# Shorter start-up: first input load split by channel half, prologue work on Pool, Vector and Tensor reordered, low-part sums dropped for early batches

A Trainium2 kernel in raw Bass, reviewed for correctness before it was run.

## The reference

~~~python
import numpy as np
import jax
import jax.numpy as jnp
def _softmax(x, axis=-1):
    return jax.nn.softmax(x, axis=axis)
def _gelu(x):
    return jax.nn.gelu(x, approximate=True)
def _silu(x):
    return jax.nn.silu(x)
def _sigmoid(x):
    return jax.nn.sigmoid(x)
def _layernorm(x, axis=-1, eps=1e-05):
    m = jnp.mean(x, axis=axis, keepdims=True)
    v = jnp.var(x, axis=axis, keepdims=True)
    return (x - m) / jnp.sqrt(v + eps)
def _scatter_add(tgt, idx, src, axis=0):
    return tgt.at[idx].add(src)
def _segment_sum(src, seg, n):
    return jax.ops.segment_sum(src, seg, n)
kernel_name = 'mk_adj_preln_d1_adj_r2_421818'
def setup_inputs(seed: int=0):
    np.random.seed(seed)
    _w = jnp.asarray
    def _rec_inputs():
        import jax
        import jax.numpy as jnp
        _gk = jax.random.key(seed)
        x = 7.22e-05 + 1 * jax.random.normal(jax.random.fold_in(_gk, 1), (32, 256, 1024), jnp.float32)
        _w = (1.0 + jnp.arange(256, dtype=jnp.float32)) ** (-0.5)
        _w = _w / _w.mean()
        _pij = jnp.clip(0.015625 * _w[:, None] * _w[None, :], 0.0, 1.0)
        _a = jax.random.uniform(jax.random.fold_in(_gk, 2), (256, 256)) < _pij
        _a = jnp.logical_or(_a, jnp.swapaxes(_a, -1, -2))
        _a = jnp.logical_or(_a, jnp.eye(256, dtype=bool))
        _af = _a.astype(jnp.float32)
        _af = _af * jax.random.uniform(jax.random.fold_in(_gk, 3), (256, 256), jnp.float32, 0.05, 0.0885215)
        adj = _af
        return (x, adj)
    x, adj = _rec_inputs()
    def _L0_gnn_setup():
        import jax, jax.numpy as jnp
        import numpy as np
        B, S, N = (8, 256, 1024)
        HID = 256
        K = 8
        def _construct_adj(x, k):
            Bn, Sn, Nn = x.shape
            fv = x.mean(axis=1)
            nf = fv / jnp.linalg.norm(fv, axis=1, keepdims=True)
            sim = nf[:, :, None] * nf[:, None, :]
            kk = min(k, Nn - 1)
            _, idx = jax.lax.top_k(sim, kk + 1)
            idx = idx[..., 1:]
            b_ix = jnp.arange(Bn)[:, None, None]
            r_ix = jnp.arange(Nn)[None, :, None]
            adj = jnp.zeros((Bn, Nn, Nn), x.dtype).at[b_ix, r_ix, idx].set(1.0)
            adj = jnp.maximum(adj, jnp.swapaxes(adj, 1, 2))
            d = jnp.arange(Nn)
            adj = adj.at[:, d, d].set(1.0)
            return adj
        def _gc(x, adj, W, b):
            deg = adj.sum(axis=2, keepdims=True)
            deg = jnp.where(deg == 0, jnp.ones_like(deg), deg)
            h = x @ W.T + b
            return jnp.einsum('bij,bjh->bih', adj / deg, h)
        key = jax.random.key(seed)
        k0, k1, k2 = jax.random.split(key, 3)
        x = jax.random.normal(k0, (B, S, N), jnp.float32)
        W1 = jax.random.normal(k1, (HID, S), jnp.float32) * 0.02
        b1 = jnp.zeros((HID,), jnp.float32)
        W2 = jax.random.normal(k2, (S, HID), jnp.float32) * 0.02
        b2 = jnp.zeros((S,), jnp.float32)
        return {'x': x, 'W1': W1, 'b1': b1, 'W2': W2, 'b2': b2}
    _L0_gnn_all = _L0_gnn_setup()
    _L0_gnn_in = {k: v for k, v in _L0_gnn_all.items() if k in ('b1', 'b2')}
    del _L0_gnn_all
    return {'x': x, 'adj': adj, 'L0_gnn_b1': _L0_gnn_in['b1'], 'L0_gnn_b2': _L0_gnn_in['b2']}
def reference(x, adj, L0_gnn_b1, L0_gnn_b2):
    import jax
    import jax.numpy as jnp
    def _L0_gnn_ref(x, W1, b1, W2, b2):
        import jax, jax.numpy as jnp
        import numpy as np
        B, S, N = (8, 256, 1024)
        HID = 256
        K = 8
        def _construct_adj(x, k):
            Bn, Sn, Nn = x.shape
            fv = x.mean(axis=1)
            nf = fv / jnp.linalg.norm(fv, axis=1, keepdims=True)
            sim = nf[:, :, None] * nf[:, None, :]
            kk = min(k, Nn - 1)
            _, idx = jax.lax.top_k(sim, kk + 1)
            idx = idx[..., 1:]
            b_ix = jnp.arange(Bn)[:, None, None]
            r_ix = jnp.arange(Nn)[None, :, None]
            adj = jnp.zeros((Bn, Nn, Nn), x.dtype).at[b_ix, r_ix, idx].set(1.0)
            adj = jnp.maximum(adj, jnp.swapaxes(adj, 1, 2))
            d = jnp.arange(Nn)
            adj = adj.at[:, d, d].set(1.0)
            return adj
        def _gc(x, adj, W, b):
            deg = adj.sum(axis=2, keepdims=True)
            deg = jnp.where(deg == 0, jnp.ones_like(deg), deg)
            h = x @ W.T + b
            return jnp.einsum('bij,bjh->bih', adj / deg, h)
        adj = _construct_adj(x, K)
        xr = jnp.swapaxes(x, 1, 2)
        h = jax.nn.relu(_gc(xr, adj, W1, b1))
        h = _gc(h, adj, W2, b2)
        return jnp.swapaxes(h, 1, 2)
    h = jnp.maximum(_layernorm(x, axis=-1), 0.0)
    x = x + _L0_gnn_ref(h, adj, L0_gnn_b1, adj, L0_gnn_b2)
    return x
_drawn_inputs = setup_inputs
def setup_inputs(seed=0):
    import zlib
    import numpy as np
    out = dict(_drawn_inputs(seed))
    spreads = {'L0_gnn_b1': (0.0, 0.386), 'L0_gnn_b2': (0.0, 0.1)}
    factors = {}
    for name, (base, spread) in spreads.items():
        noise = np.random.default_rng([zlib.crc32(name.encode()), seed]).standard_normal(out[name].shape)
        drawn = base * np.exp(spread * noise) if base else spread * noise
        out[name] = jnp.asarray(drawn.astype(out[name].dtype))
    for name, factor in factors.items():
        out[name] = (out[name] * factor).astype(out[name].dtype)
    return out
~~~

## The kernel before

This version passed the check below.

~~~python
from contextlib import ExitStack
import numpy as np
import concourse.bass as bass
from concourse import mybir
ALU = mybir.AluOpType
ACT = mybir.ActivationFunctionType
AX = mybir.AxisListType
F32 = mybir.dt.float32
F32R = mybir.dt.float32r
U32 = mybir.dt.uint32
P = 128
TOP = 8
EPS = 1e-5
HALF = 512
XS = 8
HS = 4
class Step:
    def __init__(self, k, turn=0):
        self.k, self.turn = k, turn
    def has(self, off, batches):
        return not isinstance(self.turn, int) or 0 <= self.k + off < batches
    def val(self, per=1, off=0, plus=0):
        fixed = per * (self.k + off) + plus
        return fixed if isinstance(self.turn, int) else self.turn * (8 * per) + fixed
    def pair(self, off, per=1, plus=0):
        fixed = per * ((self.k + off) // 2) + plus
        return fixed if isinstance(self.turn, int) else self.turn * (4 * per) + fixed
    def round(self, off, plus=0):
        fixed = 16 * ((self.k + off) // XS) + plus
        return fixed if isinstance(self.turn, int) else self.turn * 16 + fixed
def gnn_kernel(nc, x, wT, b1, b2, ident_in, out):
    B, S, N = x.shape
    C = S // P
    T = N // P
    NH = N // HALF
    U = C * NH
    DEG = TOP + 1
    COLS = TOP + 2
    GEN_VEC = 11 + 5 * T
    LEAD, LOOP0, TURNS = 5, 2, (B - 8) // 8
    assert LOOP0 + 8 * TURNS - 1 + LEAD < B and B % 8 == 0
    def run_steps(eng, step):
        for k in range(-LEAD, LOOP0):
            step(Step(k))
        with eng.Fori(0, TURNS) as turn:
            for k in range(LOOP0, LOOP0 + 8):
                step(Step(k, turn))
        for k in range(LOOP0 + 8 * TURNS, B + 2):
            step(Step(k))
    with ExitStack() as ctx:
        def sb(name, shape, dt=F32):
            return ctx.enter_context(nc.sbuf_tensor(name, shape, dt))
        def shared(low, full, shape):
            at = nc.sbuf_base
            both = sb(low, shape, F32R), nc.alloc_sbuf_tensor_at(full, shape, F32, offset=at)
            assert nc.sbuf_base == at + 4 * int(np.prod(shape[1:]))
            return both
        def sem(name):
            return ctx.enter_context(nc.semaphore(name))
        def psum(name, cols):
            return ctx.enter_context(nc.psum_tensor(name, [P, cols], F32))
        ps_main = psum("ps_main", U * HALF)
        ps_fv = psum("ps_fv", N)
        ps_top = psum("ps_top", HALF)
        ps_c2 = psum("ps_c2", HALF)
        w_t = sb("w_t", [P, C, S])
        w_hi = sb("w_hi", [P, C, S], F32R)
        w_lo = sb("w_lo", [P, C, S], F32R)
        bias1 = sb("bias1", [P, C])
        bias2 = sb("bias2", [P, C])
        b1_ninth = sb("b1_ninth", [P, C, 2])
        b1_8ninth = sb("b1_8ninth", [P, C, 2])
        ident = sb("ident", [P, P])
        ones = sb("ones", [P, P])
        pick_f = sb("pick_f", [P, 2, P])
        pick_row = sb("pick_row", [P, 2, P], F32R)
        minus_half = sb("minus_half", [P, 2, C])
        x_sb = sb("x_sb", [P, XS, C, N])
        h_hi = sb("h_hi", [P, HS, C, N], F32R)
        h_lo, h_f = shared("h_lo", "h_f", [P, HS, C, N])
        lo_sum = sb("lo_sum", [P, 2, N], F32R)
        r_hi = sb("r_hi", [P, 2, C, N], F32R)
        r_lo, r_f = shared("r_lo", "r_f", [P, 2, C, N])
        stats = sb("stats", [P, 2, C, NH, 6])
        mv = sb("mv", [P, 4, C, 2])
        var_eps = sb("var_eps", [P, 2, C])
        rstd = sb("rstd", [P, 2, 2, C])
        mr = sb("mr", [P, 2, 2, C])
        neg_mr = sb("neg_mr", [P, 2, 2, C])
        top_h = sb("top_h", [P, HS, C, COLS])
        relu_bias = sb("relu_bias", [P, 2, C, 2])
        r8_raw = sb("r8_raw", [P, 2, C, 2])
        r8 = sb("r8", [P, 2, C, 2])
        r8_rest = sb("r8_rest", [P, 2, C, 2])
        relu_top = sb("relu_top", [P, C, TOP])
        top_sum = sb("top_sum", [P, 2, C])
        r_sum = sb("r_sum", [P, 2, C])
        r_rest = sb("r_rest", [P, C])
        rho = sb("rho", [P, 2, C])
        sim = sb("sim", [P, N + TOP])
        sim_rest = sb("sim_rest", [P, N + TOP])
        row_a = sb("row_a", [P, N])
        top1 = sb("top1", [P, TOP])
        drop1 = sb("drop1", [P, TOP])
        top8 = sb("top8", [P, TOP])
        found = sb("found", [P, TOP], U32)
        idx = sb("idx", [P, 2, TOP], U32)
        signs = sb("signs", [P, 2])
        flags = sb("flags", [P, B // 2])
        least_signs = sb("least_signs", [P, 1])
        least = sb("least", [P, 1], U32)
        fv_col = sb("fv_col", [P, T])
        consts_loaded = sem("consts_loaded")
        memsets_done = sem("memsets_done")
        consts_done = sem("consts_done")
        x_loaded = [sem(f"x_loaded{i}") for i in range(XS)]
        x_stored = [sem(f"x_stored{i}") for i in range(XS)]
        def last_extra(i):
            return 16 * (C - 1) if i == XS - 1 else 0
        names = """bn_done aggr_done coef_steps coef_ready h_made h_hi_ready h_lo_vec h_lo_pool lo_summed fv_ready fv_copied signed
        top_steps idx_ready gathered top_summed top_ready bias_ready r8_steps r8_ready rest_ready
        top_relued m1_done r_made fix_steps rho_ready scattered r_hi_ready r_lo_ready m2_done out_done
        flags_ready least_steps least_ready vec_fence pool_fence sp_fence
        g_x g_var g_std g_vec g_h g_fv g_pick g_turned g_rows g_deg g_mix g_hw g_hwc g_mixed g_relu g_result g_out
        g_stored""".split()
        q = {n: sem(n) for n in names}
        x_dram = x.rearrange("b (c p) n -> b p c n", p=P)
        out_dram = out.rearrange("b (c p) n -> b p c n", p=P)
        block = ctx.enter_context(nc.Block())
        gx, gh, gr = x_sb[:, 0], x_sb[:, 1], x_sb[:, 2]
        hw_t = x_sb[:, 3].rearrange("p c n -> p (c n)").rearrange("p (t s) -> p t s", t=T)
        pick = x_sb[:, XS - 4:XS].rearrange("p a c n -> p (a c) n")
        mix = h_f[:].rearrange("p a c n -> p (a c) n")
        marked = r_f[:, 0, 0]
        half_banks = [ps_fv[:, 0:HALF], ps_fv[:, HALF:2 * HALF], ps_top[:], ps_c2[:]]
        def load_least(eng):
            eng.wait_ge(q["least_ready"], 1)
            one = eng.value_load(least[0:1, 0:1], min_val=0, max_val=1)
            two = eng.value_load(least[1:2, 0:1], min_val=0, max_val=1)
            general = eng.alloc_register("general")
            eng.reg_mov(general, one + two)
            return general
        def general_sync(sp):
            for i in range(XS):
                sp.wait_ge(x_stored[i], 16 * (B // XS) + last_extra(i))
            with sp.If_ne(load_least(sp), 0):
                with sp.Fori(0, B) as b:
                    sp.dma_start(gx, x_dram[bass.ds(b, 1)].rearrange("b p c n -> p (b c) n")).then_inc(q["g_x"], 16)
                    sp.wait_ge(q["g_out"], b + 1)
                    sp.dma_start(out_dram[bass.ds(b, 1)].rearrange("b p c n -> p (b c) n"), gx
                                 ).then_inc(q["g_stored"], 16)
                    sp.wait_ge(q["g_stored"], 16 * b + 16)
                    sp.sem_inc(q["sp_fence"], 1)
        def general_pool(pool):
            with pool.If_ne(load_least(pool), 0):
                with pool.Fori(0, B) as b:
                    pool.wait_ge(q["g_var"], b + 1)
                    pool.sem_inc(q["pool_fence"], 1)
                    nc.gpsimd.tensor_tensor(rstd[:, 0, 0], var_eps[:, 0], minus_half[:, 0], ALU.pow
                                            ).then_inc(q["g_std"], 1)
        def general_vector(dve):
            with dve.If_ne(load_least(dve), 0):
                with dve.Fori(0, B) as b:
                    base = b * GEN_VEC
                    count = [0]
                    def step(ins):
                        count[0] += 1
                        ins.then_inc(q["g_vec"], 1)
                        dve.wait_ge(q["g_vec"], base + count[0])
                        dve.sem_inc(q["vec_fence"], 1)
                    dve.wait_ge(q["g_x"], 16 * b + 16)
                    for c in range(C):
                        for j in range(NH):
                            step(nc.vector.bn_stats(stats[:, 0, c, j, :], gx[:, c, j * HALF:(j + 1) * HALF]))
                    for c in range(C):
                        step(nc.vector.bn_aggr(mv[:, 0, c, :], stats[:, 0, c, :, :]))
                    nc.vector.tensor_scalar(var_eps[:, 0], mv[:, 0, :, 1], EPS, None, ALU.add
                                            ).then_inc(q["g_var"], 1)
                    dve.wait_ge(q["g_std"], b + 1)
                    for c in range(C):
                        step(nc.vector.tensor_scalar(gh[:, c, :], gx[:, c, :], mv[:, 0, c, 0:1],
                                                     rstd[:, 0, 0, c:c + 1], ALU.subtract, ALU.mult))
                    nc.vector.tensor_scalar(gh, gh, 0.0, None, ALU.max).then_inc(q["g_h"], 1)
                    dve.wait_ge(q["g_fv"], b + 1)
                    step(nc.vector.tensor_copy(row_a[:], ps_main[:, 0:N]))
                    step(nc.vector.tensor_copy(fv_col[:], ps_top[:, 0:T]))
                    for t in range(T):
                        step(nc.vector.tensor_scalar(sim[:, 0:N], row_a[:], fv_col[:, t:t + 1], None, ALU.mult))
                        step(nc.vector.max(top1[:], sim[:, 0:N]))
                        step(nc.vector.tensor_copy(drop1[:, 0:1], top1[:, 0:1]))
                        step(nc.vector.match_replace(out=sim_rest[:], in_to_replace=drop1[:], in_values=sim[:],
                                                     imm_value=-3.0))
                        step(nc.vector.max(top8[:], sim_rest[:, 0:N]))
                        nc.vector.match_replace(out=marked, in_to_replace=top8[:], in_values=sim_rest[:, 0:N],
                                                imm_value=1e30).then_inc(q["g_pick"], 1)
                        dve.wait_ge(q["g_pick"], b * 2 * T + 2 * t + 1)
                        nc.vector.tensor_scalar(pick[:, t, :], marked, 1e30, None, ALU.is_ge
                                                ).then_inc(q["g_pick"], 1)
                    dve.wait_ge(q["g_pick"], b * 2 * T + 2 * T)
                    for u in range(T):
                        dve.wait_ge(q["g_turned"], b * T + u + 1)
                        nc.vector.tensor_tensor(mix[:, u, :], pick[:, u, :], ps_main[:, 0:N], ALU.max
                                                ).then_inc(q["g_rows"], 1)
                        dve.wait_ge(q["g_rows"], b * 2 * T + 2 * u + 1)
                        diagonal = mix[:, u, u * P:(u + 1) * P]
                        nc.vector.tensor_tensor(diagonal, diagonal, ident[:], ALU.max).then_inc(q["g_rows"], 1)
                    dve.wait_ge(q["g_deg"], b + 1)
                    step(nc.vector.reciprocal(row_a[:], ps_fv[:, 0:N]))
                    for t in range(T):
                        nc.vector.tensor_tensor(mix[:, t, :], mix[:, t, :], row_a[:], ALU.mult
                                                ).then_inc(q["g_mix"], 1)
                    for layer in range(2):
                        dve.wait_ge(q["g_hw"], 2 * b + layer + 1)
                        nc.vector.tensor_copy(hw_t.rearrange("p t s -> p (t s)"), ps_main[:]).then_inc(q["g_hwc"], 1)
                        dve.wait_ge(q["g_mixed"], 2 * b + layer + 1)
                        for u in range(U):
                            c, at = u // NH, slice(u % NH * HALF, (u % NH + 1) * HALF)
                            if layer == 0:
                                nc.vector.tensor_scalar(gr[:, c, at], half_banks[u], bias1[:, c:c + 1], 0.0,
                                                        ALU.add, ALU.max).then_inc(q["g_relu"], 1)
                            else:
                                nc.vector.scalar_tensor_tensor(
                                    out=gx[:, c, at], in0=half_banks[u], scalar=bias2[:, c:c + 1], in1=gx[:, c, at],
                                    op0=ALU.add, op1=ALU.add).then_inc(q["g_result"], 1)
                    dve.wait_ge(q["g_result"], b * U + U)
                    dve.sem_inc(q["g_out"], 1)
                    assert count[0] == GEN_VEC
        def general_tensor(pe):
            with pe.If_ne(load_least(pe), 0):
                with pe.Fori(0, B) as b:
                    pe.wait_ge(q["g_h"], b + 1)
                    for nh in range(NH):
                        for c in range(C):
                            nc.tensor.matmul(ps_main[:, nh * HALF:(nh + 1) * HALF], ones[:],
                                             gh[:, c, nh * HALF:(nh + 1) * HALF], start=(c == 0), stop=(c == C - 1))
                    for t in range(T):
                        for c in range(C):
                            last = nc.tensor.matmul(ps_top[:, t:t + 1], gh[:, c, t * P:(t + 1) * P], ones[:, 0:1],
                                                    start=(c == 0), stop=(c == C - 1))
                    last.then_inc(q["g_fv"], 1)
                    pe.wait_ge(q["g_pick"], b * 2 * T + 2 * T)
                    for u in range(T):
                        if u > 0:
                            pe.wait_ge(q["g_rows"], b * 2 * T + 2 * u)
                        for t in range(T):
                            last = nc.tensor.transpose(ps_main[:, t * P:(t + 1) * P],
                                                       pick[:, t, u * P:(u + 1) * P], ident[:])
                        last.then_inc(q["g_turned"], 1)
                    pe.wait_ge(q["g_rows"], b * 2 * T + 2 * T)
                    for nh in range(NH):
                        for t in range(T):
                            last = nc.tensor.matmul(ps_fv[:, nh * HALF:(nh + 1) * HALF], ones[:],
                                                    mix[:, t, nh * HALF:(nh + 1) * HALF],
                                                    start=(t == 0), stop=(t == T - 1))
                    last.then_inc(q["g_deg"], 1)
                    pe.wait_ge(q["g_mix"], b * T + T)
                    for layer, y in ((0, gh), (1, gr)):
                        if layer == 1:
                            pe.wait_ge(q["g_relu"], U * b + U)
                        for t in range(T):
                            for c in range(C):
                                last = nc.tensor.matmul(ps_main[:, t * S:(t + 1) * S], y[:, c, t * P:(t + 1) * P],
                                                        w_t[:, c, :], start=(c == 0), stop=(c == C - 1))
                        last.then_inc(q["g_hw"], 1)
                        pe.wait_ge(q["g_hwc"], 2 * b + layer + 1)
                        for u in range(U):
                            m, nh = u // NH, u % NH
                            for t in range(T):
                                last = nc.tensor.matmul(half_banks[u], hw_t[:, t, m * P:(m + 1) * P],
                                                        mix[:, t, nh * HALF:(nh + 1) * HALF],
                                                        start=(t == 0), stop=(t == T - 1))
                        last.then_inc(q["g_mixed"], 1)
        @block.sync
        def _(sp):
            for i in range(2):
                sp.dma_start(x_sb[:, i], x_dram[i]).then_inc(x_loaded[i], 16)
            sp.dma_start(w_t[:], wT.rearrange("(c p) n -> p c n", p=P)).then_inc(consts_loaded, 16)
            sp.dma_start(bias1[:], b1).then_inc(consts_loaded, 16)
            sp.dma_start(bias2[:], b2).then_inc(consts_loaded, 16)
            sp.dma_start(ident[:], ident_in).then_inc(consts_loaded, 16)
            for i in range(2, XS):
                sp.dma_start(x_sb[:, i], x_dram[i]).then_inc(x_loaded[i], 16)
            with sp.Fori(1, B // XS) as turn:
                for i in range(XS):
                    sp.wait_ge(x_stored[i], turn * 16)
                    sp.dma_start(x_sb[:, i], x_dram[bass.ds(turn * XS + i, 1)].rearrange("b p c n -> p (b c) n")
                                 ).then_inc(x_loaded[i], 16)
            general_sync(sp)
        @block.scalar
        def _(act):
            def copy_sums(s):
                if s.has(1, B):
                    act.wait_ge(q["fv_ready"], s.pair(1, plus=1))
                    nc.scalar.activation(sim[0:2, 0:N], ps_fv[0:2, :], ACT.Copy).then_inc(q["fv_copied"], 1)
            def count_positive(s):
                if s.has(1, B):
                    g = (s.k + 1) // 2 % 2
                    act.wait_ge(q["fv_copied"], s.pair(1, plus=1))
                    nc.scalar.activation(row_a[0:2, :], sim[0:2, 0:N], ACT.Sign,
                                         accum_out=signs[0:2, g:g + 1]).then_inc(q["signed"], 1)
            def norm_h(s, c, off=3):
                if not s.has(off, B):
                    return
                bb = s.k + off
                if c == 0:
                    act.wait_ge(q["coef_ready"], s.pair(off - bb % 2, plus=1))
                nc.scalar.activation(h_f[:, bb % HS, c], x_sb[:, bb % XS, c], ACT.Relu,
                                     bias=neg_mr[:, bb // 2 % 2, bb % 2, c:c + 1],
                                     scale=rstd[:, bb // 2 % 2, bb % 2, c:c + 1],
                                     accum_out=top_h[:, bb % HS, c, COLS - 1:COLS]).then_inc(q["h_made"], 1)
            def high_h(s, c, off=3):
                if s.has(off, B):
                    bb = s.k + off
                    act.wait_ge(q["h_made"], s.val(C, off, c + 1))
                    nc.scalar.activation(h_hi[:, bb % HS, c], h_f[:, bb % HS, c], ACT.Copy
                                         ).then_inc(q["h_hi_ready"], 1)
            def relu_tops(s):
                if s.has(0, B):
                    g, e = s.k // 2 % 2, s.k % 2
                    act.wait_ge(q["bias_ready"], s.pair(-e, plus=1))
                    for m in range(C):
                        nc.scalar.activation(relu_top[:, m], ps_top[:, (2 * m + e) * COLS:(2 * m + e) * COLS + TOP],
                                             ACT.Relu, bias=relu_bias[:, g, m, e:e + 1], scale=1.0 / DEG ** 2,
                                             accum_out=top_sum[:, e, m:m + 1]).then_inc(q["top_relued"], 1)
            def store(s):
                if s.has(-2, B):
                    i = (s.k - 2) % XS
                    if s.k - 2 < B - 1:
                        act.wait_ge(q["out_done"], s.val(C, -2, C))
                        act.dma_start(out_at(s, -2), x_sb[:, i]).then_inc(x_stored[i], 16)
                    else:
                        for m in range(C):
                            act.wait_ge(q["out_done"], s.val(C, -2, m + 1))
                            act.dma_start(out_at(s, -2)[:, m], x_sb[:, i, m]).then_inc(x_stored[i], 16)
            def high_r(s, c):
                if s.has(0, B):
                    g, e = s.k // 2 % 2, s.k % 2
                    if c == 0:
                        act.wait_ge(q["scattered"], s.val(1, 0, 1))
                    nc.scalar.activation(r_hi[:, s.k % 2, c], r_f[:, e, c], ACT.Identity, bias=r8[:, g, c, e:e + 1], scale=1.0
                                         ).then_inc(q["r_hi_ready"], 1)
            def relu_half(s, m):
                if not s.has(0, B):
                    return
                g, e = s.k // 2 % 2, s.k % 2
                act.wait_ge(q["m1_done"], s.val(C, 0, m + 1))
                nc.scalar.activation(r_f[:, e, m], ps_main[:, m * N:(m + 1) * N], ACT.Relu,
                                     bias=relu_bias[:, g, m, e:e + 1], scale=1.0 / DEG ** 2,
                                     accum_out=r_sum[:, e, m:m + 1]).then_inc(q["r_made"], 1)
            def out_at(s, off):
                if isinstance(s.turn, int):
                    return out_dram[s.k + off]
                return out_dram[bass.ds(s.val(1, off), 1)].rearrange("b p c n -> p (b c) n")
            def step(s):
                if s.k <= 0:
                    if s.k % 2 == 1:
                        copy_sums(s)
                    for c in range(C):
                        norm_h(s, c)
                        high_h(s, c)
                    relu_tops(s)
                    relu_half(s, 0)
                    relu_half(s, 1)
                    if s.k % 2 == 1:
                        count_positive(s)
                    high_r(s, 0)
                    high_r(s, 1)
                elif s.k % 2 == 0:
                    relu_tops(s)
                    relu_half(s, 0)
                    relu_half(s, 1)
                    norm_h(s, 1)
                    store(s)
                    high_h(s, 1)
                    high_r(s, 0)
                    high_r(s, 1)
                else:
                    copy_sums(s)
                    norm_h(s, 0)
                    relu_tops(s)
                    relu_half(s, 0)
                    high_h(s, 0)
                    relu_half(s, 1)
                    norm_h(s, 1)
                    count_positive(s)
                    store(s)
                    high_h(s, 1)
                    norm_h(s, 0, 4)
                    high_h(s, 0, 4)
                    high_r(s, 0)
                    high_r(s, 1)
            run_steps(act, step)
            for i in range(XS):
                act.wait_ge(x_stored[i], 16 * (B // XS) + last_extra(i))
        @block.gpsimd
        def _(pool):
            def hold(s, name, value):
                pool.wait_ge(q[name], value)
                pool.sem_inc(q["pool_fence"], 1)
            def load_idx(e, g):
                return nc.values_load_multi_w_load_instructions(
                    idx[e:e + 1, g, :], engines=[mybir.EngineType.Pool], min_val=0, max_val=N - 1,
                    skip_runtime_bounds_check_because="idx is clamped to N - 1 and unsigned")[1]
            nc.gpsimd.memset(minus_half[:], -0.5).then_inc(q["pool_fence"], 1)
            pool.wait_ge(q["pool_fence"], 1)
            def low_h(s, c):
                if not s.has(3, B):
                    return
                bb = s.k + 3
                pool.wait_ge(q["h_hi_ready"], s.val(C, 3, c + 1))
                nc.gpsimd.tensor_tensor(h_lo[:, bb % HS, c], h_f[:, bb % HS, c], h_hi[:, bb % HS, c].bitcast(F32),
                                        ALU.subtract).then_inc(q["h_lo_pool"], 1)
            def sum_low(s):
                if s.k < -1 or not s.has(3, B):
                    return
                bb = s.k + 3
                pool.wait_ge(q["h_lo_vec"], s.val(1, 3, 1))
                pool.wait_ge(q["h_lo_pool"], s.val(1, 3, 1))
                if s.k >= 1:
                    pool.wait_ge(q["fv_ready"], s.pair(1 if s.k % 2 else 0, plus=1))
                nc.gpsimd.tensor_tensor(lo_sum[:, bb % 2, :], h_lo[:, bb % HS, 0].bitcast(F32),
                                        h_lo[:, bb % HS, 1].bitcast(F32), ALU.add).then_inc(q["lo_summed"], 1)
            def coefficients(s):
                if not s.has(4, B):
                    return
                j = (s.k + 4) // 2 % 2
                mv_pair = mv[:, (s.k + 4) % 4:(s.k + 4) % 4 + 2]
                hold(s, "aggr_done", s.pair(4, 2 * C, 2 * C))
                nc.gpsimd.tensor_scalar(var_eps[:], mv_pair[:, :, :, 1], EPS, None, ALU.add
                                        ).then_inc(q["coef_steps"], 1)
                hold(s, "coef_steps", s.pair(4, 3, 1))
                nc.gpsimd.tensor_tensor(rstd[:, j], var_eps[:], minus_half[:], ALU.pow
                                        ).then_inc(q["coef_steps"], 1)
                hold(s, "coef_steps", s.pair(4, 3, 2))
                nc.gpsimd.tensor_tensor(mr[:, j], mv_pair[:, :, :, 0], rstd[:, j], ALU.mult
                                        ).then_inc(q["coef_steps"], 1)
                hold(s, "coef_steps", s.pair(4, 3, 3))
                nc.gpsimd.tensor_scalar(neg_mr[:, j], mr[:, j], -1.0, None, ALU.mult
                                        ).then_inc(q["coef_ready"], 1)
            def gather(s):
                if not s.has(1, B):
                    return
                g = (s.k + 1) // 2 % 2
                hold(s, "idx_ready", s.pair(1, plus=1))
                for e in range(2):
                    sl = (s.k + 1 + e) % HS
                    for t, v in enumerate(load_idx(e, g)):
                        last = nc.gpsimd.tensor_tensor(
                            top_h[:, sl, :, t:t + 1], h_hi[:, sl, :, bass.ds(v, 1)].bitcast(F32),
                            h_lo[:, sl, :, bass.ds(v, 1)].bitcast(F32), ALU.add)
                last.then_inc(q["gathered"], 1)
            def scatter(s):
                if not s.has(0, B):
                    return
                nodes = load_idx(s.k % 2, s.k // 2 % 2)
                hold(s, "rho_ready", s.val(1, 0, 1))
                for v in nodes:
                    last = nc.gpsimd.tensor_copy(r_f[:, s.k % 2, :, bass.ds(v, 1)],
                                                 rho[:, s.k % 2, :].rearrange("p (c o) -> p c o", o=1))
                last.then_inc(q["scattered"], 1)
            def keep_flag(s):
                if not s.has(1, B):
                    return
                g = (s.k + 1) // 2 % 2
                hold(s, "signed", s.pair(1, plus=1))
                at = s.pair(1)
                spot = flags[0:2, at:at + 1] if isinstance(s.turn, int) else flags[0:2, bass.ds(at, 1)]
                nc.gpsimd.tensor_copy(spot, signs[0:2, g:g + 1]).then_inc(q["flags_ready"], 1)
            def step(s):
                if s.k % 2 == 0:
                    low_h(s, 0)
                    scatter(s)
                    sum_low(s)
                    coefficients(s)
                else:
                    gather(s)
                    scatter(s)
                    low_h(s, 1)
                    sum_low(s)
                    keep_flag(s)
            run_steps(pool, step)
            general_pool(pool)
        @block.vector
        def _(dve):
            def hold(name, value):
                dve.wait_ge(q[name], value)
                dve.sem_inc(q["vec_fence"], 1)
            def rows_top(s):
                if not s.has(1, B):
                    bn(s, 5, 0)
                    return
                g = (s.k + 1) // 2 % 2
                hold("fv_copied", s.pair(1, plus=1))
                nc.vector.max(top1[0:2], sim[0:2, 0:N]).then_inc(q["top_steps"], 1)
                bn(s, 5, 0, [0])
                hold("top_steps", s.pair(1, 5, 1))
                nc.vector.tensor_copy(drop1[0:2, 0:1], top1[0:2, 0:1]).then_inc(q["top_steps"], 1)
                hold("top_steps", s.pair(1, 5, 2))
                nc.vector.match_replace(out=sim_rest[0:2], in_to_replace=drop1[0:2], in_values=sim[0:2],
                                        imm_value=-3.0).then_inc(q["top_steps"], 1)
                bn(s, 5, 0, [1])
                hold("top_steps", s.pair(1, 5, 3))
                nc.vector.max(top8[0:2], sim_rest[0:2, 0:N]).then_inc(q["top_steps"], 1)
                hold("top_steps", s.pair(1, 5, 4))
                nc.vector.max_index(found[0:2], top8[0:2], sim_rest[0:2, 0:N]).then_inc(q["top_steps"], 1)
                hold("top_steps", s.pair(1, 5, 5))
                nc.vector.tensor_scalar(idx[0:2, g, :], found[0:2], N - 1, None, ALU.min).then_inc(q["idx_ready"], 1)
            def bn(s, off, c, halves=range(NH)):
                if not s.has(off, B):
                    return
                i, e = (s.k + off) % XS, (s.k + off) % 2
                dve.wait_ge(x_loaded[i], s.round(off, 16))
                for j in halves:
                    nc.vector.bn_stats(stats[:, e, c, j, :], x_sb[:, i, c, j * HALF:(j + 1) * HALF]
                                       ).then_inc(q["bn_done"], 1)
            def bn_end(s, off):
                if s.has(off, B):
                    hold("bn_done", s.val(C * NH, off, C * NH))
                    for c in range(C):
                        nc.vector.bn_aggr(mv[:, (s.k + off) % 4, c, :], stats[:, (s.k + off) % 2, c, :, :]
                                          ).then_inc(q["aggr_done"], 1)
            def fix(s):
                if not s.has(0, B):
                    return
                e, g = s.k % 2, s.k // 2 % 2
                dve.wait_ge(q["r_made"], s.val(C, 0, C))
                nc.vector.tensor_tensor(r_rest[:], r_sum[:, e, :], top_sum[:, e, :], ALU.subtract
                                        ).then_inc(q["fix_steps"], 1)
                dve.wait_ge(q["fix_steps"], s.val(1, 0, 1))
                dve.wait_ge(q["rest_ready"], s.pair(-1 if s.k % 2 else 0, plus=1))
                nc.vector.scalar_tensor_tensor(out=rho[:, e, :], in0=r_rest[:], scalar=DEG / N,
                                               in1=r8_rest[:, g, :, e], op0=ALU.mult, op1=ALU.add
                                               ).then_inc(q["rho_ready"], 1)
            def out_half(s, m):
                if not s.has(-1, B):
                    return
                i = (s.k - 1) % XS
                part = x_sb[:, i, m]
                dve.wait_ge(q["m2_done"], s.val(C, -1, m + 1))
                nc.vector.scalar_tensor_tensor(out=part, in0=ps_main[:, m * N:(m + 1) * N], scalar=bias2[:, m:m + 1],
                                               in1=part, op0=ALU.add, op1=ALU.add).then_inc(q["out_done"], 1)
            def low_h(s, c):
                if not s.has(3, B):
                    return
                bb = s.k + 3
                dve.wait_ge(q["h_hi_ready"], s.val(C, 3, c + 1))
                nc.vector.tensor_tensor(h_lo[:, bb % HS, c], h_f[:, bb % HS, c], h_hi[:, bb % HS, c].bitcast(F32),
                                        ALU.subtract).then_inc(q["h_lo_vec"], 1)
            def low_r(s, c):
                if not s.has(0, B):
                    return
                dve.wait_ge(q["r_hi_ready"], s.val(C, 0, c + 1))
                nc.vector.scalar_tensor_tensor(out=r_lo[:, s.k % 2, c], in0=r_f[:, s.k % 2, c],
                                               scalar=r8[:, s.k // 2 % 2, c, s.k % 2:s.k % 2 + 1],
                                               in1=r_hi[:, s.k % 2, c].bitcast(F32), op0=ALU.add, op1=ALU.subtract
                                               ).then_inc(q["r_lo_ready"], 1)
            def sum_top(s):
                if not s.has(1, B):
                    return
                sl = (s.k + 1) % HS
                dve.wait_ge(q["gathered"], s.pair(1, plus=1))
                nc.vector.tensor_reduce(top_h[:, sl:sl + 2, :, TOP], top_h[:, sl:sl + 2, :, 0:TOP], AX.X, ALU.add
                                        ).then_inc(q["top_summed"], 1)
            def small_vectors(s):
                if not s.has(1, B):
                    return
                g = (s.k + 1) // 2 % 2
                small = ps_top[:, 0:2 * C * COLS].rearrange("p (m e k) -> p m e k", m=C, e=2)
                dve.wait_ge(q["top_ready"], s.pair(1, plus=1))
                nc.vector.scalar_tensor_tensor(out=r8_raw[:, g], in0=small[:, :, :, TOP + 1], scalar=TOP / DEG / N,
                                               in1=b1_8ninth[:], op0=ALU.mult, op1=ALU.add).then_inc(q["r8_steps"], 1)
                nc.vector.scalar_tensor_tensor(out=relu_bias[:, g], in0=small[:, :, :, TOP], scalar=1.0 / DEG ** 2,
                                               in1=b1_ninth[:], op0=ALU.mult, op1=ALU.add
                                               ).then_inc(q["bias_ready"], 1)
                dve.wait_ge(q["r8_steps"], s.pair(1, 1, 1))
                nc.vector.tensor_scalar(r8[:, g], r8_raw[:, g], 0.0, None, ALU.max).then_inc(q["r8_ready"], 1)
                dve.wait_ge(q["r8_ready"], s.pair(1, plus=1))
                nc.vector.tensor_scalar(r8_rest[:, g], r8[:, g], DEG / N - 1.0, None, ALU.mult
                                        ).then_inc(q["rest_ready"], 1)
            nc.vector.memset(ones[:], 1.0).then_inc(memsets_done, 1)
            nc.vector.memset(sim[:, N:], -2.0).then_inc(memsets_done, 1)
            nc.vector.memset(drop1[:], -2.0).then_inc(memsets_done, 1)
            nc.vector.memset(pick_f[:], 0.0).then_inc(memsets_done, 1)
            dve.wait_ge(memsets_done, 4)
            for e in range(2):
                nc.vector.memset(pick_f[:, e, e:e + 1], 1.0).then_inc(memsets_done, 1)
            dve.wait_ge(memsets_done, 6)
            nc.vector.tensor_copy(pick_row[:], pick_f[:]).then_inc(consts_done, 1)
            def weight_parts():
                dve.wait_ge(consts_loaded, 64)
                nc.vector.tensor_copy(w_hi[:], w_t[:]).then_inc(consts_done, 1)
                dve.wait_ge(consts_done, 2)
                nc.vector.tensor_tensor(w_lo[:], w_t[:], w_hi[:].bitcast(F32), ALU.subtract).then_inc(consts_done, 1)
                for e in range(2):
                    nc.vector.tensor_scalar(b1_ninth[:, :, e], bias1[:], 1.0 / DEG, None, ALU.mult
                                            ).then_inc(consts_done, 1)
                    nc.vector.tensor_scalar(b1_8ninth[:, :, e], bias1[:], TOP / DEG, None, ALU.mult
                                            ).then_inc(consts_done, 1)
                dve.wait_ge(consts_done, 7)
            def step(s):
                if s.k <= 0 and s.k % 2 == 0:
                    low_h(s, 1)
                    bn(s, 5, 0)
                    bn(s, 5, 1)
                    bn_end(s, 5)
                    fix(s)
                    low_r(s, 0)
                    low_r(s, 1)
                elif s.k % 2 == 0:
                    bn(s, 5, 0)
                    bn(s, 5, 1)
                    bn_end(s, 5)
                    fix(s)
                    low_h(s, 1)
                    out_half(s, 0)
                    out_half(s, 1)
                    low_r(s, 0)
                    low_r(s, 1)
                else:
                    if s.k == -3:
                        weight_parts()
                    rows_top(s)
                    out_half(s, 0)
                    fix(s)
                    low_h(s, 0)
                    sum_top(s)
                    out_half(s, 1)
                    small_vectors(s)
                    bn(s, 5, 1)
                    bn_end(s, 5)
                    low_r(s, 0)
                    low_r(s, 1)
            run_steps(dve, step)
            dve.wait_ge(q["flags_ready"], B // 2)
            nc.vector.tensor_reduce(least_signs[0:2], flags[0:2], AX.X, ALU.min).then_inc(q["least_steps"], 1)
            dve.wait_ge(q["least_steps"], 1)
            nc.vector.tensor_scalar(least[0:2], least_signs[0:2], N - 0.5, None, ALU.is_lt
                                    ).then_inc(q["least_ready"], 1)
            general_vector(dve)
        @block.tensor
        def _(pe):
            def product(hi, lo, sem_done, before, ready=None, early=None):
                for m in range(C):
                    before(m)
                    for c in range(C):
                        if m == 0 and ready:
                            ready(c)
                        for w, y in ((w_lo, hi), (w_hi, lo), (w_hi, hi)):
                            for nh in range(NH):
                                u = m * NH + nh
                                end = c == C - 1 and w is w_hi and y is hi
                                mm = nc.tensor.matmul(ps_main[:, u * HALF:(u + 1) * HALF],
                                                      w[:, c, m * P:(m + 1) * P],
                                                      y[:, c, nh * HALF:(nh + 1) * HALF],
                                                      start=(c == 0 and w is w_lo), stop=end)
                                if end and nh == NH - 1:
                                    mm.then_inc(q[sem_done], 1)
                        if m == 0 and c == 0 and early:
                            early()
            def top_product(s, off):
                sl = (s.k + off) % HS
                pe.wait_ge(q["top_summed"], s.pair(off, plus=1))
                if s.k + off >= 2:
                    pe.wait_ge(q["top_relued"], s.val(C, off - 1, C))
                for m in range(C):
                    for c in range(C):
                        last = nc.tensor.matmul(ps_top[:, 2 * m * COLS:2 * (m + 1) * COLS],
                                                w_t[:, c, m * P:(m + 1) * P], top_h[:, sl:sl + 2, c, :],
                                                start=(c == 0), stop=(c == C - 1))
                last.then_inc(q["top_ready"], 1)
            pe.wait_ge(consts_loaded, 64)
            pe.wait_ge(consts_done, 7)
            def step(s):
                odd = s.k % 2 == 1
                loop = not isinstance(s.turn, int)
                def banks1(m):
                    if loop or s.k >= 2:
                        pe.wait_ge(q["out_done"], s.val(C, -2, m + 1))
                    elif s.k == 1:
                        pe.wait_ge(q["r_made"], s.val(C, -1, m + 1))
                if s.k == -1:
                    product(h_hi[:, 0], h_lo[:, 0], "m1_done", banks1)
                elif s.has(0, B) and (loop or s.k > 0):
                    sl = s.k % HS
                    product(h_hi[:, sl], h_lo[:, sl], "m1_done", banks1,
                            early=None if odd else lambda: top_product(s, 0))
                if s.has(-1, B):
                    def banks2(m):
                        if s.has(0, B):
                            pe.wait_ge(q["r_made"], s.val(C, 0, m + 1))
                        else:
                            pe.wait_ge(q["out_done"], s.val(C, -2, m + 1))
                    def parts2(c):
                        pe.wait_ge(q["r_lo_ready"], s.val(C, -1, c + 1))
                    product(r_hi[:, (s.k - 1) % 2], r_lo[:, (s.k - 1) % 2], "m2_done", banks2, parts2)
                if not odd and s.has(2, B):
                    if s.k + 2 >= 2:
                        pe.wait_ge(q["fv_copied"], s.pair(2))
                    else:
                        pe.wait_ge(q["h_lo_vec"], s.pair(2, 2, 2))
                        pe.wait_ge(q["h_lo_pool"], s.pair(2, 2, 2))
                    terms = []
                    for e in range(2):
                        sl = (s.k + 2 + e) % HS
                        if s.k + 2 >= 2:
                            terms += [(e, h_hi[:, sl, c]) for c in range(C)] + [(e, lo_sum[:, e])]
                        else:
                            terms += [(e, y[:, sl, c]) for c in range(C) for y in (h_lo, h_hi)]
                    for n, (e, y) in enumerate(terms):
                        if s.k + 2 >= 2 and n % (C + 1) == 0:
                            pe.wait_ge(q["h_hi_ready"], s.val(C, 2 + e, C))
                        if s.k + 2 >= 2 and n % (C + 1) == C:
                            pe.wait_ge(q["lo_summed"], s.val(1, 1 + e))
                        for nh in range(NH):
                            last = nc.tensor.matmul(ps_fv[:, nh * HALF:(nh + 1) * HALF], pick_row[:, e, :],
                                                    y[:, nh * HALF:(nh + 1) * HALF],
                                                    start=(n == 0), stop=(n == len(terms) - 1))
                    last.then_inc(q["fv_ready"], 1)
                if s.k == -1:
                    top_product(s, 1)
            run_steps(pe, step)
            general_tensor(pe)
def kernel(x, adj, L0_gnn_b1, L0_gnn_b2):
    import numpy as np
    import concourse.bacc as bacc
    from concourse.bass_utils import run_bass_kernel_spmd as run
    nc = bacc.Bacc("TRN2", target_bir_lowering=False, num_devices=1)
    arrays = {
        "x_in": np.ascontiguousarray(x),
        "w_t_in": np.ascontiguousarray(np.asarray(adj).T),
        "b1_in": np.ascontiguousarray(np.asarray(L0_gnn_b1).reshape(-1, P).T),
        "b2_in": np.ascontiguousarray(np.asarray(L0_gnn_b2).reshape(-1, P).T),
        "ident_in": np.eye(P, dtype=np.float32),
    }
    args = [nc.dram_tensor(k, a.shape, mybir.dt.from_np(a.dtype), kind="ExternalInput").ap() for k, a in arrays.items()]
    out = nc.dram_tensor("out", arrays["x_in"].shape, F32, kind="ExternalOutput").ap()
    gnn_kernel(nc, *args, out)
    r = run(nc, [arrays], core_ids=[0])
    return r.results[0]["out"]
~~~

## The change

The change shortens the pipeline's fill time. Batch 0 is loaded as two channel halves, so the Vector engine can start its statistics on the first half while the second is still arriving. In the prologue, Pool makes the low part of `h` before gathering, and Vector runs the top-k chain without interleaved statistics. The feature-sum matmuls of batches 0 to 3 read `h_lo` directly, with finer waits per batch, and `lo_sum` starts at batch 4.

~~~diff
--- before.py
+++ after.py
@@ -116,8 +116,10 @@
         x_loaded = [sem(f"x_loaded{i}") for i in range(XS)]
         x_stored = [sem(f"x_stored{i}") for i in range(XS)]
         def last_extra(i):
             return 16 * (C - 1) if i == XS - 1 else 0
+        def first_extra(i):
+            return 16 * (C - 1) if i == 0 else 0
         names = """bn_done aggr_done coef_steps coef_ready h_made h_hi_ready h_lo_vec h_lo_pool lo_summed fv_ready fv_copied signed
         top_steps idx_ready gathered top_summed top_ready bias_ready r8_steps r8_ready rest_ready
         top_relued m1_done r_made fix_steps rho_ready scattered r_hi_ready r_lo_ready m2_done out_done
         flags_ready least_steps least_ready vec_fence pool_fence sp_fence
@@ -271,10 +273,11 @@
                                                         start=(t == 0), stop=(t == T - 1))
                         last.then_inc(q["g_mixed"], 1)
         @block.sync
         def _(sp):
-            for i in range(2):
-                sp.dma_start(x_sb[:, i], x_dram[i]).then_inc(x_loaded[i], 16)
+            for c in range(C):
+                sp.dma_start(x_sb[:, 0, c], x_dram[0][:, c]).then_inc(x_loaded[0], 16)
+            sp.dma_start(x_sb[:, 1], x_dram[1]).then_inc(x_loaded[1], 16)
             sp.dma_start(w_t[:], wT.rearrange("(c p) n -> p c n", p=P)).then_inc(consts_loaded, 16)
             sp.dma_start(bias1[:], b1).then_inc(consts_loaded, 16)
             sp.dma_start(bias2[:], b2).then_inc(consts_loaded, 16)
             sp.dma_start(ident[:], ident_in).then_inc(consts_loaded, 16)
@@ -410,9 +413,9 @@
                 pool.wait_ge(q["h_hi_ready"], s.val(C, 3, c + 1))
                 nc.gpsimd.tensor_tensor(h_lo[:, bb % HS, c], h_f[:, bb % HS, c], h_hi[:, bb % HS, c].bitcast(F32),
                                         ALU.subtract).then_inc(q["h_lo_pool"], 1)
             def sum_low(s):
-                if s.k < -1 or not s.has(3, B):
+                if s.k < 1 or not s.has(3, B):
                     return
                 bb = s.k + 3
                 pool.wait_ge(q["h_lo_vec"], s.val(1, 3, 1))
                 pool.wait_ge(q["h_lo_pool"], s.val(1, 3, 1))
@@ -471,8 +474,13 @@
                     low_h(s, 0)
                     scatter(s)
                     sum_low(s)
                     coefficients(s)
+                elif s.k <= 0:
+                    low_h(s, 1)
+                    gather(s)
+                    scatter(s)
+                    keep_flag(s)
                 else:
                     gather(s)
                     scatter(s)
                     low_h(s, 1)
@@ -488,29 +496,32 @@
             def rows_top(s):
                 if not s.has(1, B):
                     bn(s, 5, 0)
                     return
+                between = [0, 1] if s.k >= 1 else []
                 g = (s.k + 1) // 2 % 2
                 hold("fv_copied", s.pair(1, plus=1))
                 nc.vector.max(top1[0:2], sim[0:2, 0:N]).then_inc(q["top_steps"], 1)
-                bn(s, 5, 0, [0])
+                bn(s, 5, 0, between[:1])
                 hold("top_steps", s.pair(1, 5, 1))
                 nc.vector.tensor_copy(drop1[0:2, 0:1], top1[0:2, 0:1]).then_inc(q["top_steps"], 1)
                 hold("top_steps", s.pair(1, 5, 2))
                 nc.vector.match_replace(out=sim_rest[0:2], in_to_replace=drop1[0:2], in_values=sim[0:2],
                                         imm_value=-3.0).then_inc(q["top_steps"], 1)
-                bn(s, 5, 0, [1])
+                bn(s, 5, 0, between[1:])
                 hold("top_steps", s.pair(1, 5, 3))
                 nc.vector.max(top8[0:2], sim_rest[0:2, 0:N]).then_inc(q["top_steps"], 1)
                 hold("top_steps", s.pair(1, 5, 4))
                 nc.vector.max_index(found[0:2], top8[0:2], sim_rest[0:2, 0:N]).then_inc(q["top_steps"], 1)
                 hold("top_steps", s.pair(1, 5, 5))
                 nc.vector.tensor_scalar(idx[0:2, g, :], found[0:2], N - 1, None, ALU.min).then_inc(q["idx_ready"], 1)
+                if not between:
+                    bn(s, 5, 0)
             def bn(s, off, c, halves=range(NH)):
                 if not s.has(off, B):
                     return
                 i, e = (s.k + off) % XS, (s.k + off) % 2
-                dve.wait_ge(x_loaded[i], s.round(off, 16))
+                dve.wait_ge(x_loaded[i], s.round(off, 16 + (16 * c if s.k + off == 0 and isinstance(s.turn, int) else first_extra(i))))
                 for j in halves:
                     nc.vector.bn_stats(stats[:, e, c, j, :], x_sb[:, i, c, j * HALF:(j + 1) * HALF]
                                        ).then_inc(q["bn_done"], 1)
             def bn_end(s, off):
@@ -693,25 +704,23 @@
                     def parts2(c):
                         pe.wait_ge(q["r_lo_ready"], s.val(C, -1, c + 1))
                     product(r_hi[:, (s.k - 1) % 2], r_lo[:, (s.k - 1) % 2], "m2_done", banks2, parts2)
                 if not odd and s.has(2, B):
-                    if s.k + 2 >= 2:
+                    if s.k >= 0:
                         pe.wait_ge(q["fv_copied"], s.pair(2))
-                    else:
-                        pe.wait_ge(q["h_lo_vec"], s.pair(2, 2, 2))
-                        pe.wait_ge(q["h_lo_pool"], s.pair(2, 2, 2))
                     terms = []
                     for e in range(2):
-                        sl = (s.k + 2 + e) % HS
-                        if s.k + 2 >= 2:
-                            terms += [(e, h_hi[:, sl, c]) for c in range(C)] + [(e, lo_sum[:, e])]
-                        else:
-                            terms += [(e, y[:, sl, c]) for c in range(C) for y in (h_lo, h_hi)]
-                    for n, (e, y) in enumerate(terms):
-                        if s.k + 2 >= 2 and n % (C + 1) == 0:
+                        slot = (s.k + 2 + e) % HS
+                        terms += [(e, c, h_hi[:, slot, c]) for c in range(C)]
+                        terms += [(e, C, lo_sum[:, e])] if s.k >= 2 else [(e, C + c, h_lo[:, slot, c]) for c in range(C)]
+                    for n, (e, part, y) in enumerate(terms):
+                        if part == 0:
                             pe.wait_ge(q["h_hi_ready"], s.val(C, 2 + e, C))
-                        if s.k + 2 >= 2 and n % (C + 1) == C:
-                            pe.wait_ge(q["lo_summed"], s.val(1, 1 + e))
+                        elif part == C and s.k >= 2:
+                            pe.wait_ge(q["lo_summed"], s.val(1, e - 1))
+                        elif part == C:
+                            pe.wait_ge(q["h_lo_vec"], s.val(1, 2 + e, 1))
+                            pe.wait_ge(q["h_lo_pool"], s.val(1, 2 + e, 1))
                         for nh in range(NH):
                             last = nc.tensor.matmul(ps_fv[:, nh * HALF:(nh + 1) * HALF], pick_row[:, e, :],
                                                     y[:, nh * HALF:(nh + 1) * HALF],
                                                     start=(n == 0), stop=(n == len(terms) - 1))
~~~

## The check

The check is the build for the chip, then a run in the instruction-level simulator with its race detector on. The run must end, and the outputs must be finite and agree with the reference within bounds. The ways it can end:

A. it passes
B. a data race: two accesses to the same memory (SBUF, PSUM or DRAM) that nothing orders, a PSUM bank conflict among them
C. a semaphore race: a wait that different increments can meet, or an increment or clear that is not ordered with a wait and can change what the wait sees
D. deadlock or hang: instructions wait on each other for ever, whether the build finds the cycle, the simulator stops, or the run times out
E. NaN or inf turns up in an output or on the way
F. wrong values: finite, but they differ from the reference by more than the check allows
G. a read of memory that was never written or still holds another tile's data, or an access out of bounds
H. the build refuses the kernel: no space, an operand or instruction that the hardware rules do not allow, or a check of the builder such as low-precision accumulation
I. the chip stops the program with an error

## The review, before the run

Constants: B=32, C=2, NH=2, XS=8, HS=4. Steps run from -5 to 1, then three turns of 2..9, then 26..33.

**x_loaded[0] (least trusted).** SP now issues two DMAs back to back, `sp.dma_start(x_sb[:, 0, c], x_dram[0][:, c]).then_inc(x_loaded[0], 16)` for c=0 and c=1. Nothing waits between them.

At k=-5, `bn(s, 5, 0)` waits for 16 + 16·0 = 16 and reads `x_sb[:, 0, 0]`. `bn(s, 5, 1)` waits for 32. The 32 is the full total and is sound.

The 16 is not tied to the c=0 transfer. Both transfers are in flight, each adds 16, and either one can supply the count. The Trainium skill's page "DMA: Bandwidth & Descriptors" says that DMAs from one queue are not completed in order. It also says that two in-flight DMAs sharing a semaphore can satisfy a wait meant for the first, and it asks for one semaphore per in-flight slot.

The old code respects this everywhere. Each x slot has its own semaphore. `consts_loaded` is waited on only at its total of 64. The split last store is waited on only at its total through `last_extra`. The new wait of 16 is the first partial wait on a semaphore with two outstanding DMAs. Only an assumption of FIFO completion on the SP queue would make it safe.

**Later rounds of slot 0.** The count after round r is 32+16r. The wait is `s.round(off, 16 + 16)`; at batch 8+8t it is 16t+16+32 = 48+16t, which matches. Other slots get `first_extra` = 0. Scalar reads x only after `coef_ready`, which follows both `bn` waits.

**lo_sum / lo_summed.** The first sum is now at k=1 for batch 4, so batch bb has count bb-3. PE waits for `s.val(1, e - 1)` = k+e-1, with bb=k+2+e, which is the same number. In the loop both sides advance 8 per turn. The last pair, at k=28 with e=1, waits for 28, and batch 31 gives 28. The reuse guard on `fv_ready` is unchanged.

**h_lo for batches 0..3.** At k=-2 and k=0, PE waits for `h_hi_ready` C·bb+C, then `h_lo_vec` and `h_lo_pool` bb+1. Each engine makes one half per batch in order, so the counts are exact. The later m1 products inherit this order on PE. The gather of batches 2 and 3 inherits it through `fv_ready`, `fv_copied` and `idx_ready`.

`h_f` shares memory with `h_lo`. Slot 2 is overwritten for batch 6 at k=3, after Scalar waited on m1 of batch 2, which PE issued after the k=0 feature sums. This is safe.

**Prologue cycles.** At k=-1 Pool's `low_h(s, 1)` needs `h_hi_ready` 6. Scalar gives that after `copy_sums` and `norm_h`, which need only `fv_ready` 1 and `coef_ready` 2, both from k=-2. The gather then needs `idx_ready` 1, which depends on none of the moved work. At k=0 PE needs `h_lo_vec` and `h_lo_pool` 4, both made first in their engines' k=0 steps. No cycle.

**bn counts.** At k=-1 `between` is empty. The two empty calls only wait, and the full call afterwards emits two statistics. Every batch still adds four to `bn_done`. The loop keeps [0] and [1].

**PSUM, shapes, numerics.** `ps_fv` is guarded from k=0 by `fv_copied` ≥ 1. Start and stop still bracket the terms. Adding `h_lo` halves separately is equivalent to within rounding. `x_dram[0][:, c]` and `x_sb[:, 0, c]` are both [128, 1024].

All but one suspicion closes. The wait of 16 on `x_loaded[0]` can be met by either half's increments, and a race detector that checks semaphores should refuse it at the start of the run.

A 31%, B 5%, C 58%, D 2%, E 0.5%, F 1.5%, G 1%, H 0.8%, I 0.2%

Forecast: C

## The result

The version failed with a semaphore race.

~~~text
SemaphoreRace: DVE (I-3482) waits for semaphore $103 x_loaded0 >= 16, which can be met by SP (I-54) (incremented it to 16) and also by SP (I-55) (incremented it to 32): on hardware the wait may pass after either.
~~~

## The repair

A later version passed the same check. Against the failing version:

~~~diff
--- before.py
+++ after.py
@@ -113,12 +113,11 @@
         consts_loaded = sem("consts_loaded")
         memsets_done = sem("memsets_done")
         consts_done = sem("consts_done")
+        first_loaded = [sem(f"first_loaded{c}") for c in range(C)]
         x_loaded = [sem(f"x_loaded{i}") for i in range(XS)]
         x_stored = [sem(f"x_stored{i}") for i in range(XS)]
         def last_extra(i):
             return 16 * (C - 1) if i == XS - 1 else 0
-        def first_extra(i):
-            return 16 * (C - 1) if i == 0 else 0
         names = """bn_done aggr_done coef_steps coef_ready h_made h_hi_ready h_lo_vec h_lo_pool lo_summed fv_ready fv_copied signed
         top_steps idx_ready gathered top_summed top_ready bias_ready r8_steps r8_ready rest_ready
         top_relued m1_done r_made fix_steps rho_ready scattered r_hi_ready r_lo_ready m2_done out_done
@@ -275,7 +274,7 @@
         @block.sync
         def _(sp):
             for c in range(C):
-                sp.dma_start(x_sb[:, 0, c], x_dram[0][:, c]).then_inc(x_loaded[0], 16)
+                sp.dma_start(x_sb[:, 0, c], x_dram[0][:, c]).then_inc(first_loaded[c], 16)
             sp.dma_start(x_sb[:, 1], x_dram[1]).then_inc(x_loaded[1], 16)
             sp.dma_start(w_t[:], wT.rearrange("(c p) n -> p c n", p=P)).then_inc(consts_loaded, 16)
             sp.dma_start(bias1[:], b1).then_inc(consts_loaded, 16)
@@ -520,7 +519,10 @@
                 if not s.has(off, B):
                     return
                 i, e = (s.k + off) % XS, (s.k + off) % 2
-                dve.wait_ge(x_loaded[i], s.round(off, 16 + (16 * c if s.k + off == 0 and isinstance(s.turn, int) else first_extra(i))))
+                if s.k + off == 0:
+                    dve.wait_ge(first_loaded[c], 16)
+                else:
+                    dve.wait_ge(x_loaded[i], s.round(off, 16 if i > 0 else 0))
                 for j in halves:
                     nc.vector.bn_stats(stats[:, e, c, j, :], x_sb[:, i, c, j * HALF:(j + 1) * HALF]
                                        ).then_inc(q["bn_done"], 1)
~~~

## Which parts matter

Each of these was run through the same check:

- only the part of the repair at lines 116 to 116 (from `x_loaded = [sem(f"x_loaded{i}") for i in range(XS)]`) of the failing version: failed with a semaphore race, as before
- the repair without its part at lines 120 to 121 (from `def first_extra(i):`) of the failing version: passed the check
- the repair without its part at lines 278 to 278 (from `sp.dma_start(x_sb[:, 0, c], x_dram[0][:, c]).then_inc(x_loaded[0], 16)`) of the failing version: deadlocked ("DeadlockException: Deadlock detected! / simulate(): machine quiescent with 21 timeline(s) still parked — deadlock: /   core 0 I-198: parked on DeviceAcquire { device: Engine { engine: Activation, component: WAIT_STAGE }, role: OTHER, parts: DeviceParts { mask: 65535, mode: 0 } }")

## Why

**The fault.** Two lines make it together. SP runs `sp.dma_start(x_sb[:, 0, c], x_dram[0][:, c]).then_inc(x_loaded[0], 16)` for c=0 and c=1, with no wait between. The Vector engine then waits on that one semaphore at `s.round(off, 16 + (16 * c if s.k + off == 0 and isinstance(s.turn, int) else first_extra(i)))`.

**The arithmetic.** At k=-5 with off=5, `s.k + off` is 0 and slot i is 0. `s.round(5, ...)` has a fixed part of 16·(0 // 8) = 0. So c=0 waits for 16 and c=1 waits for 32.

No other wait on `x_loaded[0]` has the value 16. Batch 8 comes at k=3 of the first loop turn and waits for 48, and later rounds wait for more. The wait in the message, `x_loaded0 >= 16`, is therefore the c=0 call reached through `rows_top` at k=-5, where `s.has(1, B)` is false and it goes straight to `bn(s, 5, 0)`.

SP I-54 and I-55 match the two halves in code order, taking the semaphore to 16 and then 32. Nothing makes the c=0 transfer finish before the first increments of the c=1 transfer land. If the c=1 transfer supplied part of the 16, the wait could pass before `x_sb[:, 0, 0]` had fully landed. That is what the tool states: "on hardware the wait may pass after either."

The wait for 32 in the c=1 call is different. It is the total of both transfers, so it can pass only when both are done.

**The repair.** Three edits work together:

- `first_loaded = [sem(f"first_loaded{c}") for c in range(C)]` declares one semaphore per half.
- Each half's DMA increments its own `first_loaded[c]`.
- `bn` waits `dve.wait_ge(first_loaded[c], 16)` for batch 0.

Only one DMA ever increments `first_loaded[0]`, so a count of 16 means exactly that the c=0 half has landed. This is a cure and does not merely silence the check. The overlap that the change wanted is kept.

`x_loaded[0]` now counts only the reloads, at 16, 32 and 48 for batches 8, 16 and 24. The new `s.round(off, 16 if i > 0 else 0)` gives 16(t+1) for batch 8+8t, which agrees.

**What the runs of parts show.**

- The declaration alone failed as before, since neither the increments nor the wait had moved.
- Leaving `first_extra` in place passed. Its removal is tidying, and the other three edits are sufficient.
- Without the DMA edit the run deadlocked. After its memsets, the Vector engine's k=-5 step waits on `first_loaded[0]`, and no instruction in the program increments that semaphore. Pool's coefficients need `aggr_done` from the Vector engine. Scalar's first wait, in its k=-3 step, needs `coef_ready` from Pool. The printed message names an Activation instruction but no semaphore, so its exact place is not shown.

The reordered Pool steps, the `rows_top` interleaving, the `sum_low` start at k=1 and the new feature-sum terms are untouched by the repair, and the repaired version passed with them. They have nothing to do with the failure.

**Not settled.** No run tried the repair with only the wait edit missing. A smaller alternative is to keep the one semaphore and wait for 32 in both batch-0 calls. By the counts that is sound, but it gives up the early start on the first half. It was not run.

## On a chip

Yes, it could do harm. The Trainium skill's page "DMA: Bandwidth & Descriptors" says that two in-flight DMAs sharing a semaphore can fill the count meant for the first, and reports stale partitions observed on trn2 in one test program of that kind. By the code, `bn_stats` could then take batch 0's mean and variance from stale bytes in some partitions of the first half and give wrong values without an error; how often is not shown.

## The review in hindsight

The review forecast the right letter and named the exact wait. The deciding step was asking who could supply the count: "The 16 is not tied to the c=0 transfer. Both transfers are in flight, each adds 16, and either one can supply the count." It then separated this partial wait from the sound total of 32. It also contrasted it with `consts_loaded` and the split last store, which are waited on only at their totals.

One supporting sentence is true only of the work moved within the k=-1 step. Under prologue cycles it says that `idx_ready` 1 "depends on none of the moved work". `idx_ready` 1 needs `fv_copied` 1, hence `fv_ready` 1. At k=-2 PE waits for `h_lo_pool` 1 and 2 before that, and the first comes from Pool's `low_h(s, 1)` at k=-3, which the new branch also lists first. The conclusion still holds: Pool's `gather` and `scatter` both return at once at k=-3, so the order of Pool's work there is unchanged and no cycle is added.

## What to carry to other kernels

When one DMA is split into several, look at every wait on its semaphore. When the transfers are issued with no wait between them, a wait below the count that all of them together bring it to names no particular transfer, whatever order the DMAs were issued in. Check that the wait is for that full count, or that each piece has its own semaphore. When increments move to a new semaphore, move the waits with them and recount the later rounds of the old one: in the runs above, moving the wait without the increment deadlocked.
